# A change to a kernel

A Trainium2 kernel in Tile for eight cores. Each change is traced through the code before it is run; then its result is given, and at the end why.

## The inputs

From the reference program:

~~~python
kernel_name = 'mk_adj_resnorm_d1_adj_r2_9131c3'
_drawn_inputs = setup_float32
def setup_float32(seed: int=0):
    np.random.seed(seed)
    _w = jnp.asarray
    def _rec_inputs():
        import jax
        import jax.numpy as jnp
        _gk = jax.random.key(0)
        x = -0.0005963 + 1.001 * jax.random.normal(jax.random.fold_in(_gk, 1), (2048, 256), jnp.float32)
        _a = jax.random.bernoulli(jax.random.fold_in(_gk, 2), 0.00390625, (2048, 2048))
        _af = _a.astype(jnp.float32)
        adj = _af
        return (x, adj)
    x, adj = _rec_inputs()
    def _L0_gnn_setup():
        import jax, jax.numpy as jnp
        import numpy as np
        N = 3072
        D_IN = 256
        D_OUT = 256
        DENSITY = 0.005
        key = jax.random.key(0)
        ks = jax.random.split(key, 12)
        x = jax.random.normal(ks[0], (N, D_IN), dtype=jnp.float32)
        adj_a = (jax.random.uniform(ks[1], (N, N)) < DENSITY).astype(jnp.float32)
        adj_b = (jax.random.uniform(ks[2], (N, N)) < DENSITY).astype(jnp.float32)
        W_sa = jax.random.normal(ks[3], (D_IN, D_OUT), dtype=jnp.float32) * (1.414 / np.sqrt(D_IN + D_OUT))
        a_sa = jax.random.normal(ks[4], (1, 2 * D_OUT), dtype=jnp.float32) * (1.414 / np.sqrt(1 + 2 * D_OUT))
        stdv = 1.0 / np.sqrt(D_OUT)
        W_gcnb = jax.random.uniform(ks[5], (D_IN, D_OUT), minval=-stdv, maxval=stdv, dtype=jnp.float32)
        b_gcnb = jax.random.uniform(ks[6], (D_OUT,), minval=-stdv, maxval=stdv, dtype=jnp.float32)
        s = 1.0 / np.sqrt(2 * D_IN)
        Wa = jax.random.uniform(ks[7], (1, 2 * D_IN), minval=-s, maxval=s, dtype=jnp.float32)
        ba = jax.random.uniform(ks[8], (1,), minval=-s, maxval=s, dtype=jnp.float32)
        Wb = jax.random.uniform(ks[9], (1, 2 * D_IN), minval=-s, maxval=s, dtype=jnp.float32)
        bb = jax.random.uniform(ks[10], (1,), minval=-s, maxval=s, dtype=jnp.float32)
        return {'x': x, 'adj_a': adj_a, 'adj_b': adj_b, 'W_sa': W_sa, 'a_sa': a_sa, 'W_gcnb': W_gcnb, 'b_gcnb': b_gcnb, 'Wa': Wa, 'ba': ba, 'Wb': Wb, 'bb': bb}
    _L0_gnn_all = _L0_gnn_setup()
    _L0_gnn_in = {k: v for k, v in _L0_gnn_all.items() if k in ('W_sa', 'a_sa', 'W_gcnb', 'b_gcnb', 'Wa', 'ba', 'Wb', 'bb')}
    del _L0_gnn_all
    return {'x': x, 'adj': adj, 'L0_gnn_W_sa': _L0_gnn_in['W_sa'], 'L0_gnn_a_sa': _L0_gnn_in['a_sa'], 'L0_gnn_W_gcnb': _L0_gnn_in['W_gcnb'], 'L0_gnn_b_gcnb': _L0_gnn_in['b_gcnb'], 'L0_gnn_Wa': _L0_gnn_in['Wa'], 'L0_gnn_ba': _L0_gnn_in['ba'], 'L0_gnn_Wb': _L0_gnn_in['Wb'], 'L0_gnn_bb': _L0_gnn_in['bb']}
def setup_float32(seed=0):
    import zlib
    import numpy as np
    out = dict(_drawn_inputs(seed))
    spreads = {}
    factors = {'L0_gnn_a_sa': 2.762, 'L0_gnn_b_gcnb': 8.0, 'L0_gnn_Wa': 2.769}
    for name, (base, spread) in spreads.items():
        noise = np.random.default_rng([zlib.crc32(name.encode()), seed]).standard_normal(out[name].shape)
        drawn = base * np.exp(spread * noise) if base else spread * noise
        out[name] = jnp.asarray(drawn.astype(out[name].dtype))
    for name, factor in factors.items():
        out[name] = (out[name] * factor).astype(out[name].dtype)
    return out
def setup_inputs():
    return {k: jnp.asarray(v).astype(jnp.bfloat16) for k, v in setup_float32(0).items()}
~~~

## The kernel

This version passes the check below.

~~~python
import concourse.bass as bass
import concourse.tile as tile
from concourse import mybir
from concourse.libnrt import PhysicalAddress, get_dma_mask_from_physical, logical_to_physical_core_id
from concourse.masks import make_identity
F32 = mybir.dt.float32
BF = mybir.dt.bfloat16
ALU = mybir.AluOpType
ACTF = mybir.ActivationFunctionType
ENG = mybir.EngineType
GROUPS = [list(range(8))]
GS = 258
HS = 258
def input_shard_spec():
    return {
        "adj": (("core_a", "core_b", "hbm"), None),
        "x": (("core_a", "core_b", "hbm"), None),
    }
def kernel(tc, ins, outs):
    nc = tc.nc
    x, adj = ins["x"], ins["adj"]
    W, a = ins["L0_gnn_W_sa"], ins["L0_gnn_a_sa"]
    Wg, bg = ins["L0_gnn_W_gcnb"], ins["L0_gnn_b_gcnb"]
    Wa, ba, Wb, bb = ins["L0_gnn_Wa"], ins["L0_gnn_ba"], ins["L0_gnn_Wb"], ins["L0_gnn_bb"]
    out = outs[0]
    with (
        tc.sbuf_pool(name="const", bufs=1) as cp,
        tc.sbuf_pool(name="work", bufs=2) as wp,
        tc.psum_pool(name="ps_tr", bufs=2) as ptr,
        tc.psum_pool(name="ps_acc", bufs=1) as pacc,
        tc.manual_schedule(engines={ENG.PE, ENG.SP, ENG.Activation, ENG.DVE, ENG.Pool}),
    ):
        xo = cp.tile([128, 2, 256], BF, name="xo")
        W_sb = cp.tile([128, 2, 256], BF, name="W_sb")
        Wg_sb = cp.tile([128, 2, 256], BF, name="Wg_sb")
        adj_sb = [[cp.tile([128, 1024], BF, name=f"adj{t}{g}") for g in range(2)] for t in range(2)]
        a_row = cp.tile([1, 512], BF, name="a_row")
        wrow = cp.tile([8, 128], BF, name="wrow")
        brow = cp.tile([1, 258], BF, name="brow")
        adj_v = adj.rearrange("(p t) (g j) -> t g p j", t=2, g=2)
        nc.gpsimd.dma_start(out=a_row[:], in_=a[:, :])
        nc.gpsimd.dma_start(out=wrow[0:4, :], in_=Wa.rearrange("o (h f) -> (o h) f", h=4))
        nc.sync.dma_start(out=xo[:], in_=x.rearrange("(p t) d -> p t d", t=2))
        nc.sync.dma_start(out=W_sb[:], in_=W.rearrange("(k p) o -> p k o", p=128))
        nc.sync.dma_start(out=Wg_sb[:], in_=Wg.rearrange("(k p) o -> p k o", p=128))
        for t in range(2):
            for g in range(2):
                nc.sync.dma_start(out=adj_sb[t][g][:], in_=adj_v[t, g])
        wu = cp.tile([128, 128], BF, name="wu")
        nc.vector.memset(wu[:], 0.0)
        mhalf = cp.tile([128, 1], F32, name="mhalf")
        nc.vector.memset(mhalf[:], -0.5)
        ones = cp.tile([1, 128], BF, name="ones")
        nc.vector.memset(ones[:], 1.0)
        ident = cp.tile([128, 128], BF, name="ident")
        make_identity(nc, ident[:])
        nc.gpsimd.dma_start(out=wrow[4:8, :], in_=Wb.rearrange("o (h f) -> (o h) f", h=4))
        warm = cp.tile([128, 1], F32, name="warm")
        nc.scalar.activation(out=warm[:], in_=mhalf[:], func=ACTF.Exp)
        my_g = [cp.tile([128, GS], BF, name=f"my_g{t}") for t in range(2)]
        my_h = [cp.tile([128, HS], BF, name=f"my_h{t}") for t in range(2)]
        my_s = cp.tile([128, 2], F32, name="my_s")
        all_s = cp.tile([128, 8, 2], F32, name="all_s")
        all_g = [cp.tile([128, 8, GS], BF, name=f"all_g{t}") for t in range(2)]
        all_h = [cp.tile([128, 8, HS], BF, name=f"all_h{t}") for t in range(2)]
        y_all = [cp.tile([128, 8, 256], BF, name=f"y_all{t}") for t in range(2)]
        for t in range(2):
            nc.vector.memset(my_h[t][:, 256:HS], 0.0)
        wu_ps = pacc.tile([128, 128], F32, name="U0")
        def busy(n):
            for _ in range(n):
                nc.tensor.matmul(wu_ps[:], lhsT=wu[:], rhs=wu[:], start=True, stop=True)
        busy(19)
        with tc.collective(
            replica_groups=GROUPS,
            shared_outs=[t[:] for t in (all_s, *all_g, *all_h, *y_all)],
            sems=8,
        ) as cc:
            def spread(sem, every, mine, pattern="R p d -> S p R d"):
                inc = cc.remote_dma_broadcast_einops(every, mine, remote_sem=cc.sems[sem], repeat=pattern)
                cc.wait_inc(cc.sems[sem], inc, acquire=[every])
            def to_rank0(pieces, before):
                for arm in tc.SwitchCoreId([ENG.Pool, ENG.SP, ENG.DVE]):
                    rank = arm.logical % 8
                    chip = arm.logical - rank
                    def phys(lg):
                        return logical_to_physical_core_id(lg, arm.node_id_4, trn_type="TRN2")
                    root = phys(chip)
                    for (t, ps, sem), ahead in zip(pieces, before):
                        if ahead:
                            ahead()
                        if rank:
                            pa = PhysicalAddress.from_phys(root, node_id=arm.node_id_4)
                            cc.remote_dma(
                                y_all[t][ps, rank, :], y_all[t][ps, 0, :], remote_sem=cc.sems[sem], pid=pa.pnc,
                                routing_id=pa.rid, dma_engine_mask=get_dma_mask_from_physical(arm.pa.phys, root))
                        else:
                            inc = sum(get_dma_mask_from_physical(phys(chip + r), root).bit_count() for r in range(1, 8))
                            cc.wait_inc(cc.sems[sem], inc, acquire=[y_all[t][ps]])
                            nc.sync.dma_start(out=out.rearrange("(r p t) d -> t p r d", r=8, t=2)[t][ps], in_=y_all[t][ps])
            xoT = [cp.tile([128, 2, 128], BF, name=f"xoT{k}") for k in range(2)]
            aB = [pacc.tile([128, 256], F32, name=n) for n in ("U1", "misc")]
            def spread_a(l):
                nc.tensor.matmul(aB[l][:], lhsT=ones[:], rhs=a_row[:, l * 256 : (l + 1) * 256], start=True, stop=True)
            for k in range(2):
                ps = ptr.tile([128, 2, 128], BF, name="aT_ps")
                for t in range(2):
                    nc.tensor.transpose(ps[:, t, :], xo[:, t, k * 128 : (k + 1) * 128], ident[:])
                nc.scalar.copy(out=xoT[k][:], in_=ps[:])
            spread_a(1)
            spread_a(0)
            wT = pacc.tile([128, 2, 2, 2], BF, name="tps")
            nc.tensor.transpose(wT[:].rearrange("p l h k -> p (l h k)"), wrow[:], ident[0:8, 0:8])
            busy(1)
            w32 = cp.tile([128, 2, 2], F32, name="w32")
            junk = [cp.tile([128, 256], F32, name=f"junk{k}") for k in range(2)]
            def fold_a(l, k):
                nc.vector.scalar_tensor_tensor(
                    out=junk[k][:], in0=W_sb[:, k, :], scalar=1.0, in1=aB[l][:],
                    op0=ALU.mult, op1=ALU.mult, accum_out=w32[:, k, l : l + 1],
                )
            for k in range(2):
                fold_a(1, k)
            cols = cp.tile([128, 2, 2, 3], BF, name="cols")
            nc.vector.tensor_copy(out=cols[:, 0, :, 2:3], in_=w32[:, :, 1:2])
            nc.vector.tensor_copy(out=cols[:, :, :, 0:2].rearrange("p h k l -> p l h k"), in_=wT[:])
            fold_a(0, 0)
            G = [pacc.tile([128, 260], F32, name=f"G{t}") for t in range(2)]
            U = [pacc.tile([128, 260], F32, name=f"U{t}") for t in range(2)]
            def own(ps, t, cols, first=True, ks=(0, 1)):
                for k in ks:
                    nc.tensor.matmul(ps, lhsT=xoT[k][:, t, :], rhs=cols[:, k, :],
                                     start=(first and k == 0), stop=(k == 1), skip_group_check=True)
            own(G[0][:, 0:256], 0, Wg_sb)
            nc.scalar.copy(out=my_g[0][:, 0:256], in_=G[0][:, 0:256])
            own(G[1][:, 0:256], 1, Wg_sb, ks=(0,))
            rows = ptr.tile([128, 2, 3], F32, name="aT_ps")
            for t in range(2):
                own(rows[:, t], t, cols[:, 0], first=(t == 0))
            nc.vector.tensor_scalar(out=my_s[:], in0=rows[:, :, 2], scalar1=-0.99, scalar2=None, op0=ALU.mult)
            spread(7, all_s[:], my_s[:])
            for t in range(2):
                nc.vector.tensor_copy(out=my_g[t][:, 256:258], in_=rows[:, t, 0:2])
            spread(0, all_g[0][:], my_g[0][:])
            own(G[1][:, 0:256], 1, Wg_sb, ks=(1,))
            nc.scalar.copy(out=my_g[1][:, 0:256], in_=G[1][:, 0:256])
            spread(1, all_g[1][:], my_g[1][:])
            own(U[0][:, 0:256], 0, W_sb)
            fold_a(0, 1)
            own(U[1][:, 0:256], 1, W_sb)
            q = cp.tile([128, 2, 1], F32, name="q")
            nc.scalar.activation(out=q[:, :, 0], in_=my_s[:], func=ACTF.Exp, scale=0.01 / 0.99)
            wlB = cp.tile([128, 2, 128], BF, name="wlB")
            nc.vector.tensor_copy(out=wlB[:], in_=w32[:, :, 0:1].to_broadcast([128, 2, 128]))
            for t in range(2):
                nc.vector.tensor_copy(out=my_h[t][:, 256:257], in_=q[:, t])
                nc.scalar.activation(out=my_h[t][:, 0:256], in_=U[t][:, 0:256], func=ACTF.Copy, scale=q[:, t])
                spread(2 + t, all_h[t][:], my_h[t][:])
            nc.gpsimd.dma_start(out=brow[:, 0:256], in_=bg.rearrange("(o f) -> o f", o=1))
            nc.gpsimd.dma_start(out=brow[:, 256:257], in_=ba.rearrange("(o f) -> o f", o=1))
            nc.gpsimd.dma_start(out=brow[:, 257:258], in_=bb.rearrange("(o f) -> o f", o=1))
            aT = [[cp.tile([128, 2, 4, 128], BF, name=f"aT{t}{g}") for g in range(2)] for t in range(2)]
            eT = [[cp.tile([128, 2, 4, 128], BF, name=f"eT{t}{g}") for g in range(2)] for t in range(2)]
            E1 = [cp.tile([128, 2, 4, 2, 128], BF, name=f"E{g}") for g in range(2)]
            def transposes(t, g):
                ps = (ptr if t == 0 else pacc).tile([128, 2, 4, 128], BF, name="aT_ps" if t == 0 else f"U{g}")
                for b in range(2):
                    for r in range(4):
                        nc.tensor.transpose(
                            ps[:, b, r, :],
                            adj_sb[t][g][:, r * 256 : (r + 1) * 256].rearrange("p (q b) -> p b q", b=2)[:, b, :],
                            ident[:])
                nc.vector.tensor_copy(out=aT[t][g][:], in_=ps[:])
            transposes(0, 0)
            slB = pacc.tile([128, 260], F32, name="misc")
            for k in range(2):
                nc.tensor.matmul(slB[:, 0:256], lhsT=wlB[:, k], rhs=xoT[k][:].rearrange("p t i -> p (t i)"),
                                 start=(k == 0), stop=(k == 1), skip_group_check=True)
            for t in range(2):
                own(slB[:, 256 + t : 257 + t], t, wlB[:, :, 0:1], False)
            transposes(0, 1)
            Gs = [pacc.tile([128, 260], F32, name=f"G{t}") for t in range(2)]
            transposes(1, 0)
            transposes(1, 1)
            for t in range(2):
                nc.tensor.matmul(Gs[t][:, 0:258], lhsT=ones[:], rhs=brow[:], start=True, stop=False, skip_group_check=True)
            for t in range(2):
                own(Gs[t][:, 256:258], t, cols[:, 1, :, 0:2], False)
            el = cp.tile([128, 2], F32, name="el")
            nc.scalar.activation(out=el[:], in_=slB[:, 256:258], func=ACTF.Exp, scale=0.01)
            eps = cp.tile([128, 2], F32, name="eps")
            nc.vector.tensor_scalar(out=eps[:], in0=el[:], scalar1=1e-5, scalar2=None, op0=ALU.mult)
            def bound(g, b, rs):
                for r4 in rs:
                    nc.scalar.activation(out=E1[g][:, b, r4].rearrange("p t i -> p (t i)"), in_=slB[:, 0:256],
                                         func=ACTF.Exp, scale=-0.99, bias=all_s[:, g * 4 + r4, b : b + 1])
            mk = [[cp.tile([128, 2, 4, 128], BF, name=f"mk{t}{g}") for g in range(2)] for t in range(2)]
            def mask(t, g):
                nc.vector.tensor_scalar(out=mk[t][g][:], in0=aT[t][g][:], scalar1=0.0, scalar2=None, op0=ALU.not_equal)
            def weights(t, g, b=slice(0, 2)):
                nc.vector.tensor_tensor(
                    out=eT[t][g][:, b].rearrange("p b r i -> p (b r) i"), in0=mk[t][g][:, b].rearrange("p b r i -> p (b r) i"),
                    in1=E1[g][:, b, :, t, :].rearrange("p b r i -> p (b r) i"), op=ALU.min)
            Us = [(pacc.tile([128, 129], F32, name=f"U{t}"), ptr.tile([128, 128], F32, name="aT_ps")) for t in range(2)]
            def agg(t, b, g):
                for r4 in range(4):
                    nc.tensor.matmul(Gs[t][:, 0:258], lhsT=aT[t][g][:, b, r4, :], rhs=all_g[b][:, g * 4 + r4, 0:258],
                                     start=False, stop=(b == 1 and g == 1 and r4 == 3), skip_group_check=True)
            def attend(t, g, part):
                ps, sl = Us[t][part], (slice(128, 257), slice(0, 128))[part]
                for b in range(2):
                    for r4 in range(4):
                        nc.tensor.matmul(ps[:], lhsT=eT[t][g][:, b, r4, :], rhs=all_h[b][:, g * 4 + r4, sl],
                                         start=(g == 0 and b == 0 and r4 == 0), stop=(g == 1 and b == 1 and r4 == 3))
            att = cp.tile([128, 2, 2], F32, name="att")
            iatt = cp.tile([128, 2, 2], F32, name="iatt")
            zg = [cp.tile([128, 256], F32, name=f"zg{t}") for t in range(2)]
            def gate():
                for t in range(2):
                    nc.scalar.activation(out=att[:, t], in_=Gs[t][:, 256:258], func=ACTF.Tanh, scale=0.5)
                nc.vector.tensor_scalar(out=att[:], in0=att[:], scalar1=0.5, scalar2=0.5, op0=ALU.mult, op1=ALU.add)
                nc.vector.tensor_scalar(out=iatt[:, 1], in0=att[:, :, 0], scalar1=1e-30, scalar2=None, op0=ALU.max)
                nc.vector.reciprocal(out=iatt[:, 0], in_=iatt[:, 1])
                nc.vector.tensor_tensor(out=iatt[:, 1], in0=iatt[:, 0], in1=eps[:], op=ALU.mult)
                for t in range(2):
                    nc.scalar.activation(out=zg[t][:], in_=Gs[t][:, 0:256], func=ACTF.Copy, scale=att[:, t, 1:2])
            hs = [slice(128, 256), slice(0, 128)]
            z = [cp.tile([128, 256], F32, name=f"z{t}") for t in range(2)]
            th = [cp.tile([128, 256], F32, name=f"th{t}") for t in range(2)]
            y = [cp.tile([128, 256], F32, name=f"y{t}") for t in range(2)]
            den = [cp.tile([128, 2], F32, name=f"den{t}") for t in range(2)]
            st = [cp.tile([128, 2, 6], F32, name=f"st{t}") for t in range(2)]
            mv = [cp.tile([128, 2], F32, name=f"mv{t}") for t in range(2)]
            ve = [cp.tile([128, 1], F32, name=f"ve{t}") for t in range(2)]
            rstd = [cp.tile([128, 1], F32, name=f"rstd{t}") for t in range(2)]
            def steps(t):
                def norm():
                    nc.vector.tensor_scalar(out=den[t][:, 0:1], in0=Us[t][0][:, 128:129], scalar1=iatt[:, 0, t : t + 1],
                                            scalar2=iatt[:, 1, t : t + 1], op0=ALU.mult, op1=ALU.add)
                def inv():
                    nc.vector.reciprocal(out=den[t][:, 1:2], in_=den[t][:, 0:1])
                def comb(h):
                    s = hs[h]
                    nc.vector.scalar_tensor_tensor(out=z[t][:, s], in0=Us[t][h][:, 0:128], scalar=den[t][:, 1:2],
                                                   in1=zg[t][:, s], op0=ALU.mult, op1=ALU.add)
                    nc.scalar.activation(out=th[t][:, s], in_=z[t][:, s], func=ACTF.Tanh, scale=0.5)
                def resid(s):
                    nc.vector.scalar_tensor_tensor(out=y[t][:, s], in0=th[t][:, s], scalar=0.5, in1=xo[:, t, s],
                                                   op0=ALU.mult, op1=ALU.add)
                def stats(h):
                    nc.vector.bn_stats(out=st[t][:, h, :], in_=y[t][:, hs[h]])
                def aggr():
                    nc.vector.bn_aggr(out=mv[t][:], in_=st[t][:])
                def root():
                    nc.vector.tensor_scalar(out=ve[t][:], in0=mv[t][:, 1:2], scalar1=1e-5, scalar2=None, op0=ALU.add)
                def power():
                    nc.gpsimd.tensor_tensor(out=rstd[t][:], in0=ve[t][:], in1=mhalf[:], op=ALU.pow)
                def emit():
                    nc.vector.tensor_scalar(out=y_all[t][:, 0, :], in0=y[t][:], scalar1=mv[t][:, 0:1],
                                            scalar2=rstd[t][:], op0=ALU.subtract, op1=ALU.mult)
                return {"norm": norm, "inv": inv, "z0": lambda: comb(0), "z1": lambda: comb(1),
                        "y0": lambda: resid(hs[0]), "y1": lambda: resid(hs[1]),
                        "s0": lambda: stats(0), "s1": lambda: stats(1), "aggr": aggr, "root": root, "power": power, "emit": emit}
            def finish():
                f = [steps(t) for t in range(2)]
                for step in ("0norm 0inv 0z0 0z1 1norm 0y0 1inv 0y1 1z0 0s0 0s1 0aggr 1z1 0root 0power 1y0 1y1 0emit 1s0 1s1 "
                             "1aggr 1root").split():
                    f[int(step[0])][step[1:]]()
                def last():
                    f[1]["power"]()
                    f[1]["emit"]()
                to_rank0([(0, slice(0, 128), 4), (1, slice(0, 64), 5), (1, slice(64, 128), 6)], [None, last, None])
            for g in range(2):
                for t in range(2):
                    mask(t, g)
            bound(0, 0, range(4))
            bound(0, 1, range(4))
            for b in range(2):
                for t in range(2):
                    for g in range(2):
                        agg(t, b, g)
            weights(0, 0)
            weights(1, 0)
            bound(1, 0, range(4))
            for t in range(2):
                weights(t, 1, slice(0, 1))
            bound(1, 1, range(4))
            for t in range(2):
                weights(t, 1, slice(1, 2))
            gate()
            for t in range(2):
                for g in range(2):
                    for part in range(2):
                        attend(t, g, part)
            finish()
~~~

## The check

Each version is built for the chip and then run in the instruction-level simulator with its race detector on. The run must end, and the outputs must be finite and agree with the reference within bounds. A version can fail by a data race, a semaphore race, a deadlock, NaN or inf, wrong values, a read of memory that it has not written, or a refusal by the build. The simulator fills memory that was never written with NaN and refuses most reads of bytes that still belong to an earlier tile. Tile gives a tile its slot at its first write; tiles of one tag take their slots in the order in which the code first writes them, while other ready work may be reordered; a deadlock over slots is found when the kernel is built.

## Change 1, to the kernel above

~~~diff
--- before.py
+++ after.py
@@ -46,6 +46,11 @@
         for t in range(2):
             for g in range(2):
                 nc.sync.dma_start(out=adj_sb[t][g][:], in_=adj_v[t, g])
+                if (t, g) == (0, 0):
+                    nc.sync.dma_start(out=wrow[4:8, :], in_=Wb.rearrange("o (h f) -> (o h) f", h=4))
+        nc.sync.dma_start(out=brow[:, 0:256], in_=bg.rearrange("(o f) -> o f", o=1))
+        nc.sync.dma_start(out=brow[:, 256:257], in_=ba.rearrange("(o f) -> o f", o=1))
+        nc.sync.dma_start(out=brow[:, 257:258], in_=bb.rearrange("(o f) -> o f", o=1))
         wu = cp.tile([128, 128], BF, name="wu")
         nc.vector.memset(wu[:], 0.0)
         mhalf = cp.tile([128, 1], F32, name="mhalf")
@@ -54,7 +59,6 @@
         nc.vector.memset(ones[:], 1.0)
         ident = cp.tile([128, 128], BF, name="ident")
         make_identity(nc, ident[:])
-        nc.gpsimd.dma_start(out=wrow[4:8, :], in_=Wb.rearrange("o (h f) -> (o h) f", h=4))
         warm = cp.tile([128, 1], F32, name="warm")
         nc.scalar.activation(out=warm[:], in_=mhalf[:], func=ACTF.Exp)
         my_g = [cp.tile([128, GS], BF, name=f"my_g{t}") for t in range(2)]
@@ -109,9 +113,6 @@
                 nc.scalar.copy(out=xoT[k][:], in_=ps[:])
             spread_a(1)
             spread_a(0)
-            wT = pacc.tile([128, 2, 2, 2], BF, name="tps")
-            nc.tensor.transpose(wT[:].rearrange("p l h k -> p (l h k)"), wrow[:], ident[0:8, 0:8])
-            busy(1)
             w32 = cp.tile([128, 2, 2], F32, name="w32")
             junk = [cp.tile([128, 256], F32, name=f"junk{k}") for k in range(2)]
             def fold_a(l, k):
@@ -119,21 +120,23 @@
                     out=junk[k][:], in0=W_sb[:, k, :], scalar=1.0, in1=aB[l][:],
                     op0=ALU.mult, op1=ALU.mult, accum_out=w32[:, k, l : l + 1],
                 )
-            for k in range(2):
-                fold_a(1, k)
-            cols = cp.tile([128, 2, 2, 3], BF, name="cols")
-            nc.vector.tensor_copy(out=cols[:, 0, :, 2:3], in_=w32[:, :, 1:2])
-            nc.vector.tensor_copy(out=cols[:, :, :, 0:2].rearrange("p h k l -> p l h k"), in_=wT[:])
-            fold_a(0, 0)
             G = [pacc.tile([128, 260], F32, name=f"G{t}") for t in range(2)]
             U = [pacc.tile([128, 260], F32, name=f"U{t}") for t in range(2)]
-            def own(ps, t, cols, first=True, ks=(0, 1)):
-                for k in ks:
+            def own(ps, t, cols, first=True):
+                for k in range(2):
                     nc.tensor.matmul(ps, lhsT=xoT[k][:, t, :], rhs=cols[:, k, :],
                                      start=(first and k == 0), stop=(k == 1), skip_group_check=True)
             own(G[0][:, 0:256], 0, Wg_sb)
             nc.scalar.copy(out=my_g[0][:, 0:256], in_=G[0][:, 0:256])
-            own(G[1][:, 0:256], 1, Wg_sb, ks=(0,))
+            for k in range(2):
+                fold_a(1, k)
+            cols = cp.tile([128, 2, 2, 3], BF, name="cols")
+            nc.vector.tensor_copy(out=cols[:, 0, :, 2:3], in_=w32[:, :, 1:2])
+            wT = pacc.tile([128, 2, 2, 2], BF, name="tps")
+            nc.tensor.transpose(wT[:].rearrange("p l h k -> p (l h k)"), wrow[:], ident[0:8, 0:8])
+            nc.vector.tensor_copy(out=cols[:, :, :, 0:2].rearrange("p h k l -> p l h k"), in_=wT[:])
+            own(G[1][:, 0:256], 1, Wg_sb)
+            nc.scalar.copy(out=my_g[1][:, 0:256], in_=G[1][:, 0:256])
             rows = ptr.tile([128, 2, 3], F32, name="aT_ps")
             for t in range(2):
                 own(rows[:, t], t, cols[:, 0], first=(t == 0))
@@ -141,24 +144,19 @@
             spread(7, all_s[:], my_s[:])
             for t in range(2):
                 nc.vector.tensor_copy(out=my_g[t][:, 256:258], in_=rows[:, t, 0:2])
-            spread(0, all_g[0][:], my_g[0][:])
-            own(G[1][:, 0:256], 1, Wg_sb, ks=(1,))
-            nc.scalar.copy(out=my_g[1][:, 0:256], in_=G[1][:, 0:256])
-            spread(1, all_g[1][:], my_g[1][:])
-            own(U[0][:, 0:256], 0, W_sb)
-            fold_a(0, 1)
-            own(U[1][:, 0:256], 1, W_sb)
+                spread(t, all_g[t][:], my_g[t][:])
+            for k in range(2):
+                fold_a(0, k)
+            wlB = cp.tile([128, 2, 128], BF, name="wlB")
+            nc.vector.tensor_copy(out=wlB[:], in_=w32[:, :, 0:1].to_broadcast([128, 2, 128]))
             q = cp.tile([128, 2, 1], F32, name="q")
             nc.scalar.activation(out=q[:, :, 0], in_=my_s[:], func=ACTF.Exp, scale=0.01 / 0.99)
-            wlB = cp.tile([128, 2, 128], BF, name="wlB")
-            nc.vector.tensor_copy(out=wlB[:], in_=w32[:, :, 0:1].to_broadcast([128, 2, 128]))
-            for t in range(2):
+            def own_h(t):
+                own(U[t][:, 0:256], t, W_sb)
+                nc.scalar.activation(out=my_h[t][:, 0:256], in_=U[t][:, 0:256], func=ACTF.Copy, scale=q[:, t])
+            def send_h(t):
                 nc.vector.tensor_copy(out=my_h[t][:, 256:257], in_=q[:, t])
-                nc.scalar.activation(out=my_h[t][:, 0:256], in_=U[t][:, 0:256], func=ACTF.Copy, scale=q[:, t])
                 spread(2 + t, all_h[t][:], my_h[t][:])
-            nc.gpsimd.dma_start(out=brow[:, 0:256], in_=bg.rearrange("(o f) -> o f", o=1))
-            nc.gpsimd.dma_start(out=brow[:, 256:257], in_=ba.rearrange("(o f) -> o f", o=1))
-            nc.gpsimd.dma_start(out=brow[:, 257:258], in_=bb.rearrange("(o f) -> o f", o=1))
             aT = [[cp.tile([128, 2, 4, 128], BF, name=f"aT{t}{g}") for g in range(2)] for t in range(2)]
             eT = [[cp.tile([128, 2, 4, 128], BF, name=f"eT{t}{g}") for g in range(2)] for t in range(2)]
             E1 = [cp.tile([128, 2, 4, 2, 128], BF, name=f"E{g}") for g in range(2)]
@@ -171,14 +169,18 @@
                             adj_sb[t][g][:, r * 256 : (r + 1) * 256].rearrange("p (q b) -> p b q", b=2)[:, b, :],
                             ident[:])
                 nc.vector.tensor_copy(out=aT[t][g][:], in_=ps[:])
+            own_h(0)
             transposes(0, 0)
+            for t in range(2):
+                send_h(t)
+            transposes(0, 1)
+            own_h(1)
             slB = pacc.tile([128, 260], F32, name="misc")
             for k in range(2):
                 nc.tensor.matmul(slB[:, 0:256], lhsT=wlB[:, k], rhs=xoT[k][:].rearrange("p t i -> p (t i)"),
                                  start=(k == 0), stop=(k == 1), skip_group_check=True)
             for t in range(2):
                 own(slB[:, 256 + t : 257 + t], t, wlB[:, :, 0:1], False)
-            transposes(0, 1)
             Gs = [pacc.tile([128, 260], F32, name=f"G{t}") for t in range(2)]
             transposes(1, 0)
             transposes(1, 1)
@@ -206,9 +208,9 @@
                 for r4 in range(4):
                     nc.tensor.matmul(Gs[t][:, 0:258], lhsT=aT[t][g][:, b, r4, :], rhs=all_g[b][:, g * 4 + r4, 0:258],
                                      start=False, stop=(b == 1 and g == 1 and r4 == 3), skip_group_check=True)
-            def attend(t, g, part):
+            def attend(t, b, part):
                 ps, sl = Us[t][part], (slice(128, 257), slice(0, 128))[part]
-                for b in range(2):
+                for g in range(2):
                     for r4 in range(4):
                         nc.tensor.matmul(ps[:], lhsT=eT[t][g][:, b, r4, :], rhs=all_h[b][:, g * 4 + r4, sl],
                                          start=(g == 0 and b == 0 and r4 == 0), stop=(g == 1 and b == 1 and r4 == 3))
@@ -231,7 +233,6 @@
             den = [cp.tile([128, 2], F32, name=f"den{t}") for t in range(2)]
             st = [cp.tile([128, 2, 6], F32, name=f"st{t}") for t in range(2)]
             mv = [cp.tile([128, 2], F32, name=f"mv{t}") for t in range(2)]
-            ve = [cp.tile([128, 1], F32, name=f"ve{t}") for t in range(2)]
             rstd = [cp.tile([128, 1], F32, name=f"rstd{t}") for t in range(2)]
             def steps(t):
                 def norm():
@@ -251,20 +252,19 @@
                     nc.vector.bn_stats(out=st[t][:, h, :], in_=y[t][:, hs[h]])
                 def aggr():
                     nc.vector.bn_aggr(out=mv[t][:], in_=st[t][:])
-                def root():
-                    nc.vector.tensor_scalar(out=ve[t][:], in0=mv[t][:, 1:2], scalar1=1e-5, scalar2=None, op0=ALU.add)
                 def power():
-                    nc.gpsimd.tensor_tensor(out=rstd[t][:], in0=ve[t][:], in1=mhalf[:], op=ALU.pow)
+                    nc.gpsimd.tensor_scalar(out=rstd[t][:], in0=mv[t][:, 1:2], scalar1=1e-5, scalar2=-0.5,
+                                            op0=ALU.add, op1=ALU.pow)
                 def emit():
                     nc.vector.tensor_scalar(out=y_all[t][:, 0, :], in0=y[t][:], scalar1=mv[t][:, 0:1],
                                             scalar2=rstd[t][:], op0=ALU.subtract, op1=ALU.mult)
                 return {"norm": norm, "inv": inv, "z0": lambda: comb(0), "z1": lambda: comb(1),
                         "y0": lambda: resid(hs[0]), "y1": lambda: resid(hs[1]),
-                        "s0": lambda: stats(0), "s1": lambda: stats(1), "aggr": aggr, "root": root, "power": power, "emit": emit}
+                        "s0": lambda: stats(0), "s1": lambda: stats(1), "aggr": aggr, "power": power, "emit": emit}
             def finish():
                 f = [steps(t) for t in range(2)]
-                for step in ("0norm 0inv 0z0 0z1 1norm 0y0 1inv 0y1 1z0 0s0 0s1 0aggr 1z1 0root 0power 1y0 1y1 0emit 1s0 1s1 "
-                             "1aggr 1root").split():
+                for step in ("0norm 0inv 0z0 0z1 1norm 0y0 1inv 0y1 1z0 0s0 0s1 0aggr 0power 1z1 1y0 1y1 0emit 1s0 1s1 "
+                             "1aggr").split():
                     f[int(step[0])][step[1:]]()
                 def last():
                     f[1]["power"]()
@@ -273,23 +273,20 @@
             for g in range(2):
                 for t in range(2):
                     mask(t, g)
-            bound(0, 0, range(4))
-            bound(0, 1, range(4))
+            for b in range(2):
+                for g in range(2):
+                    bound(g, b, range(4))
             for b in range(2):
                 for t in range(2):
                     for g in range(2):
                         agg(t, b, g)
-            weights(0, 0)
-            weights(1, 0)
-            bound(1, 0, range(4))
-            for t in range(2):
-                weights(t, 1, slice(0, 1))
-            bound(1, 1, range(4))
-            for t in range(2):
-                weights(t, 1, slice(1, 2))
+            for b in range(2):
+                for g in range(2):
+                    for t in range(2):
+                        weights(t, g, slice(b, b + 1))
             gate()
             for t in range(2):
-                for g in range(2):
+                for b in range(2):
                     for part in range(2):
-                        attend(t, g, part)
+                        attend(t, b, part)
             finish()
~~~

### Trace

1. The diff, hunk by hunk.
 - Loads: `wrow[4:8]` and the three `brow` DMAs move from `nc.gpsimd` to `nc.sync`.
 - `wT` (tag `tps`) moves below `own(G[0])`; `busy(1)` on `wu_ps` (tag `U0`) goes.
 - `fold_a(1, k)`, `cols` and `own` are rearranged. `own` loses `ks`, and G[1] becomes one pair of matmuls.
 - `spread(0)` and `spread(1)` (semaphores 0 and 1) follow the `my_g` columns. Both `fold_a(0, k)` come after them.
 - The `my_h` loop splits into `own_h` (PE into `U{t}`, ScalarE into columns 0:256) and `send_h` (VectorE column 256, then `spread(2 + t)`).
 - New calls: `own_h(0)`, `transposes(0, 0)`, both `send_h`, `transposes(0, 1)`, `own_h(1)`, then `slB` (tag `misc`).
 - `attend` is called per `b`. `ve` and `root` go, and `power` becomes a two-op `tensor_scalar` on Pool.
 - `bound` and `weights` run with `b` outermost.

2. Moved loads. `wrow[0:4]` still arrives from the gpsimd queue and `wrow[4:8]` now from sync. These are disjoint partitions of one tile, and the transpose `wrow[:]` reads all eight rows after both DMAs in program order, so Tile tracks both dependencies. `brow` columns 0:256, 256:257 and 257:258 cover the 258 that `rhs=brow[:]` reads. The three loads are plain bf16 copies with no cast, which the HWDGE path accepts. Nothing is left unwritten here.

3. PSUM tags. `pacc` has U0, U1, misc, tps, G0 and G1, six banks; `ptr` adds two `aT_ps` slots, eight in all. Each tile is at most 2 KiB per partition. No tag is added.

4. Could the slots wait in a ring, given that the schedule is manual on every engine?
 - U0 is `wu_ps`, `U[0]`, `transposes(1,0)`, `Us[0][0]`. `wu_ps` has only PE writers, now just the 19, all ahead of `own_h(0)`. `U[0]` is freed by ScalarE's `my_h[0]` activation.
 - U1 is `aB[0]`, `U[1]`, `transposes(1,1)`, `Us[1][0]`. `aB[0]` is last read by `fold_a(0, 1)`. That VectorE op stands ahead of the copy in `transposes(0, 0)`, and its inputs come from earlier PE work, so `own_h(1)` on PE gets its bank.
 - misc is `aB[1]`, then `slB`; `fold_a(1, 1)` frees it early.
 - `aT_ps` goes: two `xoT` tiles, `rows`, `transposes(0,0)`, `transposes(0,1)`, two `Us`. `rows` is read by `my_s` and the two `my_g` copies, all before VectorE's `transposes(0,0)` copy. The slot for `transposes(0,1)` therefore comes free without needing later PE work.
 No cycle appears in these edges.

5. VectorE order at the top: `fold_a(1,0)`, `fold_a(1,1)`, `cols[..., 2:3]`, then the copy from `wT`. PE does both `spread_a`, `own(G[0])` and the `wT` transpose, none of which needs a VectorE result from this stretch. `own(rows[:, t], t, cols[:, 0])` then reads columns 0:3 of `cols`, written by both copies.

6. `rows` accumulation flags: t=0, k=0 has start, and t=1 has `first=False`. The start clears the bits of the whole bank, so the first t=1 matmul overwrites its own columns 3:6 and the second adds. This agrees with the Trainium skill's PSUM page on two groups sharing a bank.

7. `my_g`: `spread(t, all_g[t][:], my_g[t][:])` sends 258 columns. Columns 0:256 come from the ScalarE copies of G[0] and G[1], both written above the loop; columns 256:258 come from the VectorE copy one line before. Both trips are fully written.

8. Is `my_h` equally complete at each send? Its row is `HS = 258` columns.
 - Before the collective, `nc.vector.memset(my_h[t][:, 256:HS], 0.0)` writes columns 256 and 257 for both t.
 - `own_h(0)`: `out=my_h[0][:, 0:256]` is written from `U[0]`.
 - `send_h(0)`: column 256 takes `q[:, 0]`, then `spread(2, all_h[0][:], my_h[0][:])` reads 258 written columns.
 - `send_h(1)`: column 256 takes `q[:, 1]`, then `spread(3, all_h[1][:], my_h[1][:])` reads columns 0:258 of `my_h[1]`.
 - `own_h(1)`, the only writer of `my_h[1][:, 0:256]`, stands after the send loop and after `transposes(0, 1)`.

9. Can any mechanism put the writer first? Tile takes dependencies from the order in which instructions are traced. At `spread(3)` the recorded writers of `my_h[1]` are the memset and the `q` copy, both in columns 256:258. The later activation is a write after that read, so the tracked edge runs from broadcast to activation, which keeps the wrong order. Scheduling cannot reverse it. No other line names `my_h[1]` with columns 0:256; the deleted loop held the activation ahead of its spread.

10. What lies in those bytes? `my_h[1]` is its own tile in pool `const` with `bufs=1`, under its own name, and no earlier tile is shown in that slot. The 256 bf16 columns, 512 bytes on each of 128 partitions, have never been written, so they hold the simulator's NaN fill. The broadcast takes them on every core into `all_h[1]`. `attend(t, 1, part)` would then multiply slices 128:257 and 0:128 of it, spoiling `Us` and every output.

11. Remaining places.
 - `attend`: start at b=0, g=0, r4=0, stop at b=1, g=1, r4=3. With b outermost these are the first and last of 16 matmuls per part, and parts 0 and 1 sit in separate banks.
 - `weights(t, g, slice(b, b + 1))` reads E1 columns that `bound(g, b)` wrote; all four `bound` calls come first.
 - `power` on Pool reads `mv`, in SBUF, adds 1e-5 and raises to -0.5: the same formula as `root` plus `mhalf`. Its operands avoid PSUM. `mhalf` remains for the warm activation.
 - The step string no longer names `root`, and the dictionary no longer holds it.
 - Semaphores 0 to 3 and 7 each keep one broadcast and one wait.

12. Weighing. The early send of `my_h[1]` occurs on every schedule and every core, before any arithmetic on `all_h[1]`. NaN in the output would be its later consequence, so the alternative label is E. The first event should be the broadcast's read of 256 never-written columns, and the forecast is a failure as an uninitialised read.

Verdict before the run: it reads memory that it has not written, or goes out of bounds (chance of passing: 3 in 100).

### Result

The version was refused by the build.

~~~text
AssertionError: tensor_scalar on nc.gpsimd: op0=add and op1=pow must each be one of bypass, add, subtract, mult, max, min, is_equal, is_gt, is_ge, is_le, is_lt, the Pool engine's TENSOR_SCALAR op set (neuron-cc: NCC_IXCG966 "Instruction engine check failed (Pool)"; a bit-vector op pair is a Vector-engine-only form there, NCC_IBIR766). not_equal and the bit-vector ops run on nc.vector.tensor_scalar; divide, pow, mod and abs_max on neither engine's tensor_scalar
~~~

## Trying a fix

The build refuses the changed body of `power`: `nc.gpsimd.tensor_scalar` with `op0=ALU.add, op1=ALU.pow`. The message lists Pool's op set; `add` is in it and `pow` is not, and it rules `pow` out of VectorE's `tensor_scalar` too. Step 11 compared only the formula. Before the change, VectorE added 1e-5 into `ve` and Pool raised it by `tensor_tensor` against `mhalf`, a form that passed. This repair takes that form and a written base tile; putting both operations inside `power` leaves the shortened step list alone. A second fault waits behind the refusal, found in steps 8 to 10: `send_h(1)` broadcasts `my_h[1]` before `own_h(1)` writes columns 0:256. Moving `own_h(1)` ahead of the send loop completes the row and keeps the split.

~~~diff
--- before.py
+++ after.py
@@ -172,8 +172,8 @@
             own_h(0)
             transposes(0, 0)
+            own_h(1)
             for t in range(2):
                 send_h(t)
             transposes(0, 1)
-            own_h(1)
             slB = pacc.tile([128, 260], F32, name="misc")
             for k in range(2):
@@ -234,4 +234,5 @@
             st = [cp.tile([128, 2, 6], F32, name=f"st{t}") for t in range(2)]
             mv = [cp.tile([128, 2], F32, name=f"mv{t}") for t in range(2)]
+            ve = [cp.tile([128, 1], F32, name=f"ve{t}") for t in range(2)]
             rstd = [cp.tile([128, 1], F32, name=f"rstd{t}") for t in range(2)]
             def steps(t):
@@ -254,6 +255,6 @@
                     nc.vector.bn_aggr(out=mv[t][:], in_=st[t][:])
                 def power():
-                    nc.gpsimd.tensor_scalar(out=rstd[t][:], in0=mv[t][:, 1:2], scalar1=1e-5, scalar2=-0.5,
-                                            op0=ALU.add, op1=ALU.pow)
+                    nc.vector.tensor_scalar(out=ve[t][:], in0=mv[t][:, 1:2], scalar1=1e-5, scalar2=None, op0=ALU.add)
+                    nc.gpsimd.tensor_tensor(out=rstd[t][:], in0=ve[t][:], in1=mhalf[:], op=ALU.pow)
                 def emit():
                     nc.vector.tensor_scalar(out=y_all[t][:, 0, :], in0=y[t][:], scalar1=mv[t][:, 0:1],
~~~

Both instruction forms in `power` stood in the passing kernel, and each `my_h` row is now complete before its spread. `own_h(1)` takes the U1 bank once `fold_a(0, 1)` has read `aB[0]`, and that fold precedes the VectorE copy of `transposes(0, 0)`, so no slot cycle arises. The VectorE add for t=1 now sits inside the switch arms, where `rstd[1]` is first written as well. `ve` costs two tiny tiles. A hidden third fault is the remaining risk. Chance of passing: 88 in 100.

The patched version passed the check.

The run confirms that both edits together cure the refusal and complete `my_h[1]` before its send; neither ran alone, nor was the patched version run on a chip. It gives up the add folded into Pool and the place of `own_h(1)` behind `transposes(0, 1)`; sending `my_h[1]` below that place would also complete the row first. "Step 11 compared only the formula" is false: that step also checked that the operands avoid PSUM.

## Why change 1 failed

The deciding rule comes from the message: on Pool each op of a `tensor_scalar` must belong to that instruction's own set, whatever `tensor_tensor` accepts.

The second fault has its own rule: a broadcast waits for the writes of its source that are traced before it, and a write traced after it cannot supply its data. The deleted loop held each `my_h` activation ahead of its spread.

On a chip. The build refuses this version, so no program exists and nothing reaches a chip.

The trace in hindsight. Step 11 missed the refusal. It passed `power` because it "reads `mv`, in SBUF, adds 1e-5 and raises to -0.5: the same formula as `root` plus `mhalf`". That sentence is true, but it covers value and memory only; the step never asked whether `tensor_scalar` on Pool accepts `pow`. The diff shows a changed instruction form, and the printed kernel uses `pow` only in `nc.gpsimd.tensor_tensor`, splitting off the add; that should have raised the question. The op list itself is known from the message.

Step 12 ranked a run-time read first, though any build refusal precedes it. Steps 8 to 10 describe a real second fault in the code, which no run showed because the build stopped first; the patched version calls `own_h(1)` before the send loop, so it does not have it. Step 3's eight banks and step 11's 16 matmuls recount correctly.

To carry over. Whenever a change writes a `tensor_scalar` on `nc.gpsimd`, by folding two instructions into one or otherwise, check each of its ops against that instruction's own op set on that engine; `pow` is accepted in the passing kernel's `tensor_tensor` but not there.
